# A change to a kernel

A Trainium2 kernel in raw Bass. Each change is traced through the code before it is run; then its result is given, and at the end why.

## The inputs

From the reference program:

~~~python
kernel_name = 'mk_adaln_ffn_d1_seqx_r2_c5e9a0'
~~~

The reference program's inputs, by name, type and shape:

~~~text
x: float32 [8, 512, 2048]
itok_B_6_15: int32 [8]
L0_cond_base_weight: float32 [2048, 2048]
L0_cond_base_bias: float32 [2048]
L0_cond_lora_A_w: float32 [32, 16, 2048]
L0_cond_lora_B_w: float32 [32, 2048, 16]
L0_ffn_Wq: float32 [64, 2048]
L0_ffn_Wr: float32 [48, 64]
L0_ffn_aux_keys: float32 [512, 64]
L0_ffn_aux_values: float32 [512, 2048]
L0_ffn_Wvd: float32 [128, 2048]
L0_ffn_Wvu: float32 [2048, 128]
L0_ffn_Wu1: float32 [512, 2048]
L0_ffn_bu1: float32 [512]
L0_ffn_Wu2: float32 [1, 512]
L0_ffn_bu2: float32 [1]
L0_ffn_gate_w1: float32 []
L0_ffn_gate_bias: float32 []
L0_ffn_log_rel: float32 [512]
~~~

## The kernel

This version passes the check below. Parts that the changes do not touch are left out, as marked.

~~~python
import concourse.bass as bass
from concourse import mybir
from contextlib import ExitStack
P = 128
D = 2048
KT = D // P
NB = 8
S = 512
TT = S // P
RANK = 16
REP = 3
KL = REP * 2 * RANK
BOT = 64
RDIM = 48
SLOTS = 512
VB = 128
FU = D // 4
FT = FU // P
NTOK = NB * S
WCOL = D + BOT
WHALF = D // 2
NXR = 8
NTILES = NB * KT
SENTINEL = -3.0e38
MASKED = -1.0e30
# ... lines 26 to 45 left out
):
    f32 = mybir.dt.float32
    f32r = mybir.dt.float32r
    ALU = mybir.AluOpType
    ACT = mybir.ActivationFunctionType
    AX = mybir.AxisListType
    h_dram = nc.dram_tensor("h_dram", (NB, KT, P, S), f32, kind="Internal").ap()
    r_dram = nc.dram_tensor("r_dram", (NB, KT, P, S), f32, kind="Internal").ap()
    ctx = ExitStack()
    with ctx:
        def sb(name, shape, dt=f32):
            return ctx.enter_context(nc.sbuf_tensor(name, shape, dt))
        def sem(name):
            return ctx.enter_context(nc.semaphore(name))
        def wait(eng, semaphore, value):
            if isinstance(value, int) and value <= 0:
                return
            eng.wait_ge(semaphore, value)
        xh = sb("xh", [P, KT, S], f32r)
        xl = sb("xl", [P, KT, S], f32r)
        xraw = sb("xraw", [P, NXR, S])
        wraw = sb("wraw", [P, 2, WHALF + BOT])
        wsp = sb("wsp", [P, 2, 2 * WCOL], f32r)
        ids_sb = sb("ids_sb", [1, NB], mybir.dt.int32)
        a_raw = sb("a_raw", [P, KT, RANK])
        a_sp = sb("a_sp", [P, KT, REP, 2, RANK], f32r)
        b_raw = sb("b_raw", [KL, S])
        b_sp = sb("b_sp", [KL, TT, S], f32r)
        ax_sp = sb("ax_sp", [KL, S], f32r)
        stage = sb("stage", [P, 4, S])
        h_sp = sb("h_sp", [P, 2, 2, S], f32r)
        sq = sb("sq", [P, S])
        sum_h = sb("sum_h", [P, S])
        sum_hh = sb("sum_hh", [P, S])
        qa = sb("qa", [P, S], f32r)
        qb = sb("qb", [P, S], f32r)
        rep = sb("rep", [P, S])
        att = sb("att", [P, S])
        wt_sp = sb("wt_sp", [P, 2, TT, P], f32r)
        g_a = sb("g_a", [P, SLOTS], f32r)
        g_b = sb("g_b", [P, SLOTS], f32r)
        k_a = sb("k_a", [P, SLOTS], f32r)
        k_b = sb("k_b", [P, SLOTS], f32r)
        v_sp = sb("v_sp", [P, 2, TT, VB], f32r)
        z_all = sb("z_all", [P, NB, S])
        ident = sb("ident", [P, P])
        ones = sb("ones", [P, P])
        bias_sb = sb("bias_sb", [P, KT])
        bu1_sb = sb("bu1_sb", [P, FT])
        wu2_sb = sb("wu2_sb", [P, FT])
# ... lines 96 to 118 left out
        diag = sum_hh
        zg = sq
        z_sp = wsp[:, 1, 0:2 * S].rearrange("p (a s) -> p a s", a=2)
        wvu_hi = wsp[:, 0, 0:D]
        wvu_lo = wsp[:, 0, WCOL + BOT:WCOL + BOT + D]
        r_last = [xraw[:, 4 + o, :] for o in range(4)] + [xraw[:, o, :] for o in range(4)] \
            + [z_all[:, b, :] for b in range(NB - 1)] + [rep[:]]
        h_in = xraw[:, 0:4, :]
        r_in = xraw[:, 4:8, :]
        wvd_sb = z_all[:, 4:8, :].rearrange("p b (k v) -> p (b k) v", v=VB)
        values_in = z_all[:, 0:4, :]
        keys_sb = stage[0:BOT, 0, :]
        rk_sb = stage[0:RDIM, 1, :]
        wr_sb = stage[0:RDIM, 2, 0:BOT]
        wrt_sb = stage[0:BOT, 3, 0:RDIM]
        bank = [ctx.enter_context(nc.psum_tensor(f"bank{i}", [P, 512], f32)) for i in range(8)]
        main_ps = bank[0:2]
        q_ps, lora_ps, sc_ps, at_ps, wt_ps, z_ps = bank[2:8]
        stat_ps = z_ps[:, P:P + 2 * TT]
        aux_last = [bank[4], bank[5], bank[0], bank[1]]
        u_ps = [bank[0], bank[1], bank[3], bank[2]]
        aux_ps = bank[4:6]
        gate_ps = bank[6]
        learned_ps = bank[7][:, 0:TT]
        mean_ps = bank[7][:, 8:9]
        ids_in = sem("ids_in")
        keys_in = sem("keys_in")
        small_in = sem("small_in")
        wvd_in = sem("wvd_in")
        values_ready = [sem(f"values_ready{i}") for i in range(4)]
# ... lines 149 to 154 left out
        setup_act = sem("setup_act")
        setup_dve = sem("setup_dve")
        vslice_used = sem("vslice_used")
        xh_ready = sem("xh_ready")
# ... lines 159 to 163 left out
        al_ready = sem("al_ready")
        bh_ready = sem("bh_ready")
        bl_ready = sem("bl_ready")
        lora_done = sem("lora_done")
        axh_ready = sem("axh_ready")
        ax_ready = sem("ax_ready")
        main_done = sem("main_done")
        h_ready = sem("h_ready")
        sq_ready = sem("sq_ready")
# ... lines 173 to 192 left out
        wt_done = sem("wt_done")
        wth_ready = sem("wth_ready")
        wtl_ready = sem("wtl_ready")
        z_done = sem("z_done")
        z_ready = sem("z_ready")
        mstep = sem("mstep")
        ln_ready = sem("ln_ready")
# ... lines 200 to 214 left out
        SUB = ALU.subtract
        TOPK_STEPS = 5
        GATE_STEPS = 9
        LATE_SLICE = 12
        WVU_STEPS = (6, 9)
        QUERY_STEP = [4, 4, 5, 5]
        AUX_AT = {k: [] for k in range(KT)}
        for i in range(KT):
            AUX_AT[6 + i // 2 if i < 14 else i - 1].append(i)
        STEP_OF = {o: k for k, os in AUX_AT.items() for o in os}
        block = ctx.enter_context(nc.Block())
        @block.sync
        def _(sp):
            sp.dma_start(ids_sb[:], ids).then_inc(ids_in, 16)
            def load_x(b, k):
                sp.dma_start(xraw[:, k % NXR, :], x[b, k]).then_inc(raw_in[k % NXR], 16)
            def load_w(tile, half):
                n0, n1 = (0, WHALF) if half == 0 else (WHALF, WCOL)
                sp.dma_start(wraw[:, half, 0:n1 - n0], w[tile, :, n0:n1]).then_inc(w_in[half], 16)
            def adapter(b):
                return sp.value_load(ids_sb[0:1, bass.ds(b, 1)], min_val=0, max_val=lora_a.shape[0] - 1)
            def load_b(b, c):
                which = adapter(b)
                wait(sp, bl_ready, b * TT + c)
                for r in range(2 * REP):
                    sp.dma_start(b_raw[r * RANK:(r + 1) * RANK, :], lora_b[which, c]).then_inc(b_in, 16)
            for k in range(NXR // 2):
                load_x(0, k)
# ... lines 243 to 253 left out
            load_b(0, 0)
            sp.dma_start(keys_sb, keys_t).then_inc(keys_in, 16)
            sp.dma_start(wr_sb, wr).then_inc(keys_in, 16)
            sp.dma_start(wrt_sb, wr_t).then_inc(keys_in, 16)
            sp.dma_start(rep[BOT:BOT + 1, :], log_rel).then_inc(keys_in, 16)
            sp.dma_start(rep[96:97, :], log_rel).then_inc(keys_in, 16)
            sp.dma_start(bias_sb[:], base_bias).then_inc(small_in, 16)
            sp.dma_start(bu1_sb[:], bu1).then_inc(small_in, 16)
            sp.dma_start(wu2_sb[:], wu2).then_inc(small_in, 16)
            for dst, src in ((bu2_sb, bu2), (gw_sb, gate_w1), (gb_sb, gate_bias)):
                sp.dma_start(dst[:], src.broadcast_to([P, 1])).then_inc(small_in, 16)
            def row(b, last, values=False):
                for o in range(KT):
                    n = b * KT + o
                    if values:
                        if o == 0:
                            sp.dma_start(wvd_sb, wvd_t).then_inc(wvd_in, 16)
                        wait(sp, vslice_used, o - 4 + 1)
                        sp.dma_start(values_in[:, o % 4, :], values_t[o]).then_inc(values_ready[o % 4], 16)
                    tile = (o + 1) % KT if not (last and o == KT - 1) else KT
                    for half in range(2):
                        wait(sp, wl_ready, 2 * n + half + 1)
                        load_w(tile, half)
                    if o == 1 and not last:
                        which = adapter(b + 1)
                        wait(sp, al_ready, b + 1)
                        sp.dma_start(a_raw[:], lora_a[which]).then_inc(a_in, 16)
                    if o % TT == 1 and not (last and o > KT - TT):
                        load_b(b + (o // TT + 1) // TT, (o // TT + 1) % TT)
                    if o == 2:
                        for k in range(NXR):
                            wait(sp, xl_ready, b * KT + k + NXR + 1)
                            load_x(b + 1, k)
                for k in range(NXR, KT):
                    wait(sp, xl_ready, (b + 1) * KT + k - NXR + 1)
                    load_x(b + 1, k)
# ... lines 290 to 312 left out
            def row2(c, h_row, r_row):
                for k in range(KT):
                    if h_row:
                        if isinstance(c, int) and c == 0 and k < 4:
                            sp.wait_ge(xl_ready, NB * KT + 8 + k + 1)
                        else:
                            wait(sp, hl_ready, NTILES + c * KT + k - 4 + 1)
                        sp.dma_start(h_in[:, k % 4, :], h_dram[c, k]).then_inc(raw_in[k % 4], 16)
                    if r_row:
                        for o in range(KT):
                            if (k == 4 if o < 4 else k == min(KT - 1, STEP_OF[o - 4] + 3)):
                                load_r(c - 1, o)
# ... lines 325 to 337 left out
        def _(pool):
            filled = ((ones[:], 1.0), (ident[:], 0.0), (qb[BOT:P, :].bitcast(f32), 1.0),
                      (g_b[BOT:P, :].bitcast(f32), 0.0), (k_b[BOT:P, :].bitcast(f32), 0.0))
            for i, (tile, value) in enumerate(filled):
                wait(pool, consts, i)
                pool.memset(tile, value).then_inc(consts, 1)
            pool.wait_ge(consts, 5)
            pool.affine_select(out=ident[:], in_=ident[:], compare_op=ALU.not_equal, fill=1.0, base=0,
                               pattern=[[-1, P]], channel_multiplier=1).then_inc(consts, 1)
        @block.scalar
        def _(act):
            def to_hi(dst, src):
                return act.activation(dst, src, ACT.Copy)
            def split_x_hi(b, k):
                wait(act, raw_in[k % NXR], 16 * (2 * b + k // NXR + 1))
                wait(act, x_used, (b - 1) * KT + k + 1)
                wait(act, r_ready, (b - 1) * KT + k + 1)
                to_hi(xh[:, k, :], xraw[:, k % NXR, :]).then_inc(xh_ready, 1)
            def split_w_hi(m, slot, halves):
                for half in halves:
                    n = WHALF + half * BOT
                    wait(act, w_in[half], 16 * (m + 1))
                    if half == 0:
                        wait(act, h_used, m - 1)
                    to_hi(wsp[:, slot, half * WHALF:half * WHALF + n], wraw[:, half, 0:n])\
                        .then_inc(wh_ready, 1)
            def split_a_hi(b):
                wait(act, a_in, 16 * (b + 1))
                wait(act, lora_done, b)
                for r in range(REP):
                    last = to_hi(a_sp[:, :, r, 0, :], a_raw[:])
                last.then_inc(ah_ready, 1)
            def exp_tile(i):
                wait(act, topk, TOPK_STEPS * (i + 1))
                act.activation(att[:], att[:], ACT.Exp, bias=nmax[:], accum_out=esum[:])\
                    .then_inc(exp_ready, 1)
            def wt_hi(i):
                wait(act, wt_done, i + 1)
                wait(act, z_done, i)
                to_hi(wt_sp[:, 0, :, :], wt_ps[:].rearrange("p (s t) -> p s t", s=TT))\
                    .then_inc(wth_ready, 1)
            def z_copy(b, t):
                wait(act, z_done, b * TT + t + 1)
                act.activation(z_all[:, b, t * P:(t + 1) * P], z_ps[:, 0:P], ACT.Copy)\
                    .then_inc(z_ready, 1)
            def query_hi(b):
                wait(act, h_used, (b + 1) * KT)
                wait(act, wgt_ready, b * TT)
                wait(act, wt_done, b * TT)
                act.activation(att[0:BOT, :], q_ps[BOT:P, :], ACT.Copy).then_inc(qt_ready, 1)
                wait(act, qf_ready, b + 1)
                wait(act, scores_done, b * TT)
                act.activation(qa[0:BOT, :], rep[0:BOT, :], ACT.Copy).then_inc(qh_ready, 1)
                act.activation(qb[0:BOT, :], rep[0:BOT, :], ACT.Copy).then_inc(qh_ready, 1)
            def router_key_product():
                act.wait_ge(setup_pe, 1)
                act.activation(rk_sb, main_ps[1][0:RDIM, :], ACT.Copy).then_inc(setup_act, 1)
            def factors_hi():
                act.wait_ge(keys_in, 80)
                act.wait_ge(setup_pe, 2)
                act.activation(att[0:BOT, :], q_ps[0:BOT, :], ACT.Copy, scale=float(RDIM) ** -0.5)
                act.activation(sq[0:BOT, :], keys_sb, ACT.Copy, scale=float(BOT) ** -0.5)\
                    .then_inc(setup_act, 1)
                act.wait_ge(setup_act, 2)
                act.wait_ge(consts, 6)
                for dst_a, dst_b, src in ((g_a, g_b, att), (k_a, k_b, sq)):
                    to_hi(dst_a[0:BOT, :], src[0:BOT, :])
                    to_hi(dst_a[BOT:P, :], src[0:BOT, :])
                    to_hi(dst_b[BOT:BOT + 1, :], rep[BOT:BOT + 1, :])
                    to_hi(dst_b[96:97, :], rep[96:97, :]).then_inc(setup_act, 1)
                act.wait_ge(small_in, 96)
                act.activation(gb_half[:], gb_sb[:], ACT.Copy, scale=0.5)
                act.activation(gw_half[:], gw_sb[:], ACT.Copy, scale=0.5)
                act.activation(bu2_half[:], bu2_sb[:], ACT.Copy, scale=0.5)
            def values_hi():
                act.wait_ge(vslice_used, KT)
                for s in range(TT):
                    last = to_hi(v_sp[:, 0, s, :], bank[4 + s][:, 0:VB])
                last.then_inc(setup_act, 1)
            act.wait_ge(consts, 1)
            act.activation(nmax[:], ones[:, 0:1], ACT.Copy)
            for k in range(KT):
                split_x_hi(0, k)
# ... lines 421 to 424 left out
            def store_h(b, o):
                act.dma_start(h_dram[b, o], stage[:, o % 2, :]).then_inc(h_out[o % 2], 16)
            def store_r(b, o):
                wait(act, r_ready, b * KT + o + 1)
                act.dma_start(r_dram[b, o], stage[:, 2 + o % 2, :]).then_inc(r_out[o % 2], 16)
            def row(b, first, last):
                wait(act, lora_done, b + 1)
                wait(act, main_done, b * KT)
                to_hi(ax_sp[:], lora_ps[0:KL, :]).then_inc(axh_ready, 1)
                for o in range(KT):
                    n = b * KT + o
                    t = o // TT
                    if not first and o % TT == 3:
                        wt_hi((b - 1) * TT + t)
                    if o == KT - 1:
                        for k in range(LATE_SLICE if last else KT - 1):
                            split_x_hi(b + 1, k)
                    if o % TT == 0:
                        wait(act, b_in, 2 * REP * 16 * (b * TT + t + 1))
                        wait(act, main_done, b * KT)
                        to_hi(b_sp[:, t, :], b_raw[:]).then_inc(bh_ready, 1)
                    if o < KT - 1:
                        split_w_hi(n + 1, (o + 1) % 2, (0, 1))
                    if o == 0 and not first:
                        query_hi(b - 1)
                    if not first and o % TT == 1:
                        exp_tile((b - 1) * TT + t)
                    if o == 2 and not last:
                        split_a_hi(b + 1)
                    if first and o == 0:
                        factors_hi()
                    slot = o % 2
                    wait(act, main_done, n + 1)
                    wait(act, hl_ready, n - 1)
                    wait(act, h_out[slot], 16 * (b * (KT // 2) + o // 2))
                    act.activation(stage[:, slot, :], main_ps[slot][:], ACT.Identity,
                                   bias=bias_sb[:, o:o + 1]).then_inc(h_ready, 1)
                    wait(act, h_used, n - 1)
                    wait(act, h_ready, n + 1)
                    to_hi(h_sp[:, slot, 0, :], stage[:, slot, :]).then_inc(hh_ready, 1)
                    if o == KT - 1 and not last:
                        split_w_hi(n + 1, 0, (0,))
                        split_x_hi(b + 1, KT - 1)
                        split_w_hi(n + 1, 0, (1,))
                    wait(act, s2_ready, n)
                    if first and o == 0:
                        act.wait_ge(setup_dve, 2)
                    act.activation(sq[:], stage[:, slot, :], ACT.Square).then_inc(sq_ready, 1)
                    store_h(b, o)
                    if o > 0:
                        store_r(b, o - 1)
                    if not first and o % TT == 3:
                        z_copy(b - 1, t)
                store_r(b, KT - 1)
            row(0, True, False)
            values_hi()
            row(1, False, False)
            with act.Fori(2, NB - 1) as b:
                row(b, False, False)
            row(NB - 1, False, True)
            def h_hi(c, k):
                m = c * KT + k
                wait(act, raw_in[k % 4], 16 * (2 * (NB + 1) + c * (KT // 4) + k // 4 + 1))
                wait(act, h_used, NTILES + m - 1)
                to_hi(h_sp[:, k % 2, 0, :], h_in[:, k % 4, :]).then_inc(hh_ready, 1)
            def gelus(c):
                wait(act, acc_step, c * FT)
# ... lines 492 to 498 left out
            def store_out(c, o):
                wait(act, out_ready, c * KT + o + 1)
                act.dma_start(out[c, o], stage[:, o % 4, :]).then_inc(out_in[o % 4], 16)
            def gate_act(c, k):
                if k == 2:
                    wait(act, learned_done, c + 1)
                    wait(act, gate_step, GATE_STEPS * c)
                    act.activation(sg[:], learned_ps, ACT.Tanh, bias=bu2_half[:], scale=0.5)\
                        .then_inc(tanh_ready, 1)
                if k == 3:
                    wait(act, gate_step, GATE_STEPS * c + 5)
                    act.activation(gt[:], un[:], ACT.Tanh, bias=gb_half[:], scale=gw_half[:])\
                        .then_inc(tanh_ready, 1)
                if k == 5:
                    wait(act, zg_ready, c + 1)
                    wait(act, aux_done, c * KT)
                    to_hi(z_sp[:, 0, :], zg[:]).then_inc(zgh_ready, 1)
            def row2(c, u_row, aux_row, first=False):
                for k in range(KT):
                    if u_row:
                        h_hi(c, k)
                    if first:
                        if k == 0:
                            query_hi(NB - 1)
                        if k < KT - LATE_SLICE:
                            split_x_hi(NB, LATE_SLICE + k)
                        if k in WVU_STEPS:
                            split_w_hi(NTILES, 0, (WVU_STEPS.index(k),))
                        if k % 3 == 1 and k > 1:
                            wt_hi((NB - 1) * TT + k // 3 - 1)
                        if k % 3 == 2 and k > 2:
                            z_copy(NB - 1, k // 3 - 1)
                        if k % 3 == 2 and k < 12:
                            exp_tile((NB - 1) * TT + k // 3)
                        if k == 14:
                            wait(act, mstep, 4)
                            act.activation(norm_t[:], var_t[:], ACT.Ln, bias=1.0).then_inc(ln_ready, 1)
                    if aux_row:
                        if k == 0:
                            gelus(c - 1)
                        gate_act(c - 1, k)
                        for o in AUX_AT[k]:
                            if o > 0:
                                store_out(c - 1, o - 1)
                if aux_row:
                    store_out(c - 1, KT - 1)
# ... lines 545 to 550 left out
        def _(dve):
            def lo(dst, src, hi):
                return dve.tensor_tensor(dst, src, hi.bitcast(f32), SUB)
            def split_x_lo(b, k):
                wait(dve, xh_ready, b * KT + k + 1)
                lo(xl[:, k, :], xraw[:, k % NXR, :], xh[:, k, :]).then_inc(xl_ready, 1)
            def split_w_lo(m, slot, halves=(0, 1)):
                if 0 in halves:
                    wait(dve, wh_ready, 2 * m + 1)
                    lo(wsp[:, slot, WCOL + BOT:WCOL + BOT + WHALF], wraw[:, 0, 0:WHALF],
                       wsp[:, slot, 0:WHALF]).then_inc(wl_ready, 1)
                if 1 in halves:
                    wait(dve, wh_ready, 2 * m + 2)
                    lo(wsp[:, slot, WCOL:WCOL + BOT], wraw[:, 1, WHALF:WHALF + BOT], wsp[:, slot, D:WCOL])
                    lo(wsp[:, slot, WCOL + BOT + WHALF:2 * WCOL], wraw[:, 1, 0:WHALF],
                       wsp[:, slot, WHALF:D]).then_inc(wl_ready, 1)
            def split_a_lo(b):
                wait(dve, ah_ready, b + 1)
                for r in range(REP):
                    last = lo(a_sp[:, :, r, 1, :], a_raw[:], a_sp[:, :, r, 0, :])
                last.then_inc(al_ready, 1)
            def carry():
                dve.memset(carrier[:], 0.0)
            def top_eight(i):
                selected(i)
                masked(i)
            def selected(i):
                wait(dve, scores_done, i + 1)
                carry()
                dve.max(top8[:], sc_ps[:]).then_inc(topk, 1)
                wait(dve, topk, TOPK_STEPS * i + 1)
                carry()
                dve.match_replace(rep[:], top8[:], sc_ps[:], SENTINEL).then_inc(topk, 1)
            def masked(i):
                wait(dve, topk, TOPK_STEPS * i + 2)
                dve.tensor_scalar(rep[:], rep[:], SENTINEL, MASKED, ALU.not_equal, ALU.mult)\
                    .then_inc(topk, 1)
                wait(dve, topk, TOPK_STEPS * i + 3)
                wait(dve, wt_done, i)
                dve.tensor_tensor(att[:], at_ps[:], rep[:], ALU.add).then_inc(topk, 1)
                wait(dve, topk, TOPK_STEPS * i + 4)
                dve.tensor_reduce(nmax[:], att[:], AX.X, ALU.max, negate=True).then_inc(topk, 1)
            def normalise(i):
                wait(dve, exp_ready, i + 1)
                dve.reciprocal(rsum[:], esum[:]).then_inc(rsum_ready, 1)
                wait(dve, rsum_ready, i + 1)
                dve.tensor_scalar(att[:], att[:], rsum[:], None, ALU.mult).then_inc(wgt_ready, 1)
            def wt_lo(i):
                wait(dve, wth_ready, i + 1)
                lo(wt_sp[:, 1, :, :], wt_ps[:].rearrange("p (s t) -> p s t", s=TT), wt_sp[:, 0, :, :])\
                    .then_inc(wtl_ready, 1)
            def query_lo(b):
                wait(dve, qt_ready, b + 1)
                dve.tensor_tensor(rep[0:BOT, :], q_ps[0:BOT, :], att[0:BOT, :], ALU.add)\
                    .then_inc(qf_ready, 1)
                wait(dve, qh_ready, 2 * b + 1)
                wait(dve, qf_ready, b + 1)
                lo(qa[BOT:P, :], rep[0:BOT, :], qa[0:BOT, :]).then_inc(qab_ready, 1)
            def copy_stats(b):
                wait(dve, stats_done, b + 1)
                dve.tensor_copy(stats[:, b, :, :], stat_ps.rearrange("p (a t) -> p a t", a=2))\
                    .then_inc(stats_ready, 1)
            def factors_lo():
                dve.wait_ge(setup_act, 3)
                lo(g_b[0:BOT, :], att[0:BOT, :], g_a[0:BOT, :])
                lo(g_b[96:97, :], rep[96:97, :], g_b[96:97, :]).then_inc(setup_dve, 1)
                dve.wait_ge(setup_act, 4)
                lo(k_b[0:BOT, :], sq[0:BOT, :], k_a[0:BOT, :])
                lo(k_b[96:97, :], rep[96:97, :], k_b[96:97, :]).then_inc(setup_dve, 1)
            def values_lo():
                dve.wait_ge(setup_act, 5)
                for s in range(TT):
                    last = lo(v_sp[:, 1, s, :], bank[4 + s][:, 0:VB], v_sp[:, 0, s, :])
                last.then_inc(setup_dve, 1)
            for k in range(KT):
                split_x_lo(0, k)
                if k == 2:
                    split_a_lo(0)
            split_w_lo(0, 0)
            def row(b, first, last):
                wait(dve, axh_ready, b + 1)
                lo(ax_sp[2 * RANK:4 * RANK, :], lora_ps[2 * RANK:4 * RANK, :],
                   ax_sp[2 * RANK:4 * RANK, :]).then_inc(ax_ready, 1)
                for o in range(KT):
                    n = b * KT + o
                    t = o // TT
                    slot = o % 2
                    if not first and o % TT == 1:
                        top_eight((b - 1) * TT + t)
                    if not first and o % TT == 3:
                        wt_lo((b - 1) * TT + t)
                    if o == KT - 1:
                        for k in range(LATE_SLICE if last else KT - 1):
                            split_x_lo(b + 1, k)
                    if o % TT == 0:
                        wait(dve, bh_ready, b * TT + t + 1)
                        lo(b_sp[4 * RANK:KL, t, :], b_raw[4 * RANK:KL, :], b_sp[4 * RANK:KL, t, :])\
                            .then_inc(bl_ready, 1)
                    if o < KT - 1:
                        split_w_lo(n + 1, (o + 1) % 2)
                    if o == 0 and not first:
                        copy_stats(b - 1)
                        query_lo(b - 1)
                    if not first and o % TT == 1:
                        normalise((b - 1) * TT + t)
                    if o == 2 and not last:
                        split_a_lo(b + 1)
                    if first and o == 0:
                        factors_lo()
                    h_tile = stage[:, slot, :]
                    r_tile = stage[:, 2 + slot, :]
                    wait(dve, h_ready, n + 1)
                    wait(dve, r_out[slot], 16 * (b * (KT // 2) + o // 2))
                    dve.tensor_tensor(r_tile, h_tile, xl[:, o, :].bitcast(f32), ALU.add)\
                        .then_inc(rx_ready, 1)
                    wait(dve, rx_ready, n + 1)
                    dve.tensor_tensor(r_tile, r_tile, xh[:, o, :].bitcast(f32), ALU.add)\
                        .then_inc(r_ready, 1)
                    if o == KT - 1 and not last:
                        split_w_lo(n + 1, 0, (0,))
                        split_x_lo(b + 1, KT - 1)
                    if o == 0:
                        wait(dve, stats_done, b)
                        dve.tensor_copy(sum_h[:], h_tile).then_inc(s1_ready, 1)
                    else:
                        wait(dve, s1_ready, n)
                        dve.tensor_tensor(sum_h[:], sum_h[:], h_tile, ALU.add).then_inc(s1_ready, 1)
                    wait(dve, hh_ready, n + 1)
                    lo(h_sp[:, slot, 1, :], h_tile, h_sp[:, slot, 0, :]).then_inc(hl_ready, 1)
                    if o == KT - 1 and not last:
                        split_w_lo(n + 1, 0, (1,))
                    wait(dve, sq_ready, n + 1)
                    if o == 0:
                        dve.tensor_copy(sum_hh[:], sq[:]).then_inc(s2_ready, 1)
                    else:
                        wait(dve, s2_ready, n)
                        dve.tensor_tensor(sum_hh[:], sum_hh[:], sq[:], ALU.add).then_inc(s2_ready, 1)
            row(0, True, False)
            values_lo()
# ... lines 690 to 713 left out
            def gate_dve(c, k):
# ... lines 715 to 751 left out
                if k == 4:
                    wait(dve, gate_done, c + 1)
                    wait(dve, zgl_ready, c)
                    dve.tensor_tensor(zg[:], gate_ps[:], z_all[:, c, :], ALU.mult).then_inc(zg_ready, 1)
                if k == 5:
                    wait(dve, zgh_ready, c + 1)
                    lo(z_sp[:, 1, :], zg[:], z_sp[:, 0, :]).then_inc(zgl_ready, 1)
            def add_out_last(o):
                c = NB - 1
# ... lines 761 to 775 left out
            def row2(c, u_row, aux_row, first=False):
                for k in range(KT):
                    if u_row:
                        m = NTILES + c * KT + k
                        wait(dve, hh_ready, m + 1)
                        lo(h_sp[:, k % 2, 1, :], h_in[:, k % 4, :], h_sp[:, k % 2, 0, :])\
                            .then_inc(hl_ready, 1)
                    if first:
                        if k == 0:
                            copy_stats(NB - 1)
                            query_lo(NB - 1)
                        if k < KT - LATE_SLICE:
                            split_x_lo(NB, LATE_SLICE + k)
                        if k == 3:
                            variances()
                        if k in WVU_STEPS:
                            split_w_lo(NTILES, 0, (WVU_STEPS.index(k),))
                        if k % 3 == 1 and k > 1:
                            wt_lo((NB - 1) * TT + k // 3 - 1)
                        if k % 3 == 1 and k < 12:
                            selected((NB - 1) * TT + k // 3)
                        if k % 3 == 2 and k < 12:
                            masked((NB - 1) * TT + k // 3)
                        if k % 3 == 0 and k > 0 and k < 13:
                            normalise((NB - 1) * TT + k // 3 - 1)
                        if k == 15:
                            mean_of_logs()
                            for i in range(2):
                                dve.wait_ge(h_out[i], 16 * NTILES // 2)
                                dve.wait_ge(r_out[i], 16 * NTILES // 2)
                    if aux_row:
                        gate_dve(c - 1, k)
                        for o in AUX_AT[k]:
                            if u_row:
                                add_out(c - 1, o)
                            else:
                                add_out_last(o)
# ... lines 813 to 818 left out
        def _(pe):
            def router_keys():
                pe.wait_ge(keys_in, 80)
                pe.matmul(main_ps[1][0:RDIM, :], wrt_sb, keys_sb, start=True, stop=True)\
                    .then_inc(setup_pe, 1)
            def router_factor():
                pe.wait_ge(setup_act, 1)
                pe.matmul(q_ps[0:BOT, :], wr_sb, rk_sb, start=True, stop=True).then_inc(setup_pe, 1)
            def values_pass(k):
                if k == 0:
                    pe.wait_ge(wvd_in, 16)
                pe.wait_ge(values_ready[k % 4], 16 * (k // 4 + 1))
                for s in range(TT):
                    last = pe.matmul(bank[4 + s][:, 0:VB], values_in[:, k % 4, s * P:(s + 1) * P],
                                     wvd_sb[:, k, :], start=(k == 0), stop=(k == KT - 1))
                last.then_inc(vslice_used, 1)
            def lora_a_pass(b):
                wait(pe, al_ready, b + 1)
                wait(pe, ax_ready, b)
                for k in range(KT):
                    wait(pe, xl_ready, b * KT + k + 1)
                    a_k = a_sp[:, k, :, :, :].rearrange("p r a n -> p (r a n)")
                    pe.matmul(lora_ps[0:KL, :], a_k, xh[:, k, :], start=(k == 0), stop=False)
                    last = pe.matmul(lora_ps[0:KL, :], a_k, xl[:, k, :], start=False, stop=(k == KT - 1))
                last.then_inc(lora_done, 1)
            def query_pass(n, o):
                slot = o % 2
                wait(pe, hl_ready, n + 1)
                wq = wsp[:, slot, D:D + 2 * BOT]
                pe.matmul(q_ps[:], wq, h_sp[:, slot, 0, :], start=(o == 0), stop=False)
                pe.matmul(q_ps[:], wq, h_sp[:, slot, 1, :], start=False, stop=(o == KT - 1)).then_inc(h_used, 1)
            def stats_pass(b):
                wait(pe, s2_ready, (b + 1) * KT)
                wait(pe, z_ready, b * TT)
                for i, s in enumerate((sum_h, sum_hh)):
                    for t in range(TT):
                        last = pe.matmul(stat_ps[:, i * TT + t:i * TT + t + 1], s[:, t * P:(t + 1) * P],
                                         ones[:, 0:1], start=True, stop=True)
                last.then_inc(stats_done, 1)
            def scores(b, t):
                i = b * TT + t
                if t == 0:
                    wait(pe, qab_ready, b + 1)
                    wait(pe, qh_ready, 2 * b + 2)
                wait(pe, topk, TOPK_STEPS * i)
                tok = slice(t * P, (t + 1) * P)
                pe.matmul(sc_ps[:], qa[:, tok], g_a[:], start=True, stop=False)
                pe.matmul(sc_ps[:], qb[:, tok], g_b[:], start=False, stop=True)
                pe.matmul(at_ps[:], qa[:, tok], k_a[:], start=True, stop=False)
                pe.matmul(at_ps[:], qb[:, tok], k_b[:], start=False, stop=True).then_inc(scores_done, 1)
            def transposes(i):
                wait(pe, wgt_ready, i + 1)
                wait(pe, wtl_ready, i)
                for s in range(TT):
                    last = pe.transpose(wt_ps[:, s * P:(s + 1) * P], att[:, s * P:(s + 1) * P], ident[:])
                last.then_inc(wt_done, 1)
            def z_pass(b, t):
                i = b * TT + t
                wait(pe, wtl_ready, i + 1)
                wait(pe, z_ready, i)
                if t == 0:
                    wait(pe, stats_ready, b + 1)
                parts = [(0, 0), (0, 1), (1, 0)]
                for s in range(TT):
                    for j, (v, m) in enumerate(parts):
                        last = pe.matmul(z_ps[:, 0:P], v_sp[:, v, s, :], wt_sp[:, m, s, :],
                                         start=(s == 0 and j == 0), stop=(s == TT - 1 and j == 2))
                last.then_inc(z_done, 1)
            lora_a_pass(0)
            router_keys()
            def row(b, first, last):
                for o in range(KT):
                    n = b * KT + o
                    t = o // TT
                    slot = o % 2
                    acc_ps = main_ps[slot][:]
                    if not first and o % TT == 1:
                        scores(b - 1, t)
                    if not first and o % TT == 3:
                        transposes((b - 1) * TT + t)
                    wait(pe, h_ready, n - 1)
                    for k in range(KT):
                        if k % (KT // 2) == 0:
                            wait(pe, wl_ready, 2 * n + k // (KT // 2) + 1)
                        w_hi = wsp[:, slot, k * P:(k + 1) * P]
                        w_lo = wsp[:, slot, WCOL + BOT + k * P:WCOL + BOT + (k + 1) * P]
                        pe.matmul(acc_ps, w_hi, xh[:, k, :], start=(k == 0), stop=False)
                        pe.matmul(acc_ps, w_hi, xl[:, k, :], start=False, stop=False)
                        last_k = pe.matmul(acc_ps, w_lo, xh[:, k, :], start=False, stop=False)
                        if o == KT - 1:
                            last_k.then_inc(x_used, 1)
                        if first and o == 0 and k == 8:
                            router_factor()
                        if k == QUERY_STEP[o % TT] and not (first and o == 0):
                            if o == 1:
                                wait(pe, qf_ready, b)
                                if first:
                                    pe.wait_ge(setup_act, 2)
                            query_pass(n - 1, (o - 1) % KT)
                            if o == 0:
                                stats_pass(b - 1)
                    if o == 0:
                        wait(pe, ax_ready, b + 1)
                    if o % TT == 0:
                        wait(pe, bl_ready, b * TT + t + 1)
                    pe.matmul(acc_ps, b_sp[:, t, (o % TT) * P:(o % TT + 1) * P], ax_sp[:],
                              start=False, stop=True).then_inc(main_done, 1)
                    if first:
                        values_pass(o)
                    if not first and o % TT == 3:
                        z_pass(b - 1, t)
                if not last:
                    lora_a_pass(b + 1)
                if first:
                    pe.wait_ge(setup_dve, 3)
            row(0, True, False)
            row(1, False, False)
            with pe.Fori(2, NB - 1) as b:
                row(b, False, False)
            row(NB - 1, False, True)
            def u1_pass(c, k):
                m0 = NTILES + c * KT + k
                slot = k % 2
                wait(pe, hl_ready, m0 + 1)
                if isinstance(c, int) and c == 0:
                    pe.wait_ge(xl_ready, NB * KT + k + 1)
                for m in range(FT):
                    if k == 0:
                        if isinstance(c, int) and c == 0:
                            if m == 0:
                                pe.wait_ge(h_ready, NTILES)
                            if m == 3:
                                pe.wait_ge(qf_ready, NB)
                        else:
                            wait(pe, gelu_ready, (c - 1) * FT + m + 1)
                    f = slice(m * P, (m + 1) * P)
                    pe.matmul(u_ps[m][:], xh[:, k, f], h_sp[:, slot, 0, :], start=(k == 0), stop=False)
                    pe.matmul(u_ps[m][:], xh[:, k, f], h_sp[:, slot, 1, :], start=False, stop=False)
                    last = pe.matmul(u_ps[m][:], xl[:, k, f], h_sp[:, slot, 0, :], start=False,
                                     stop=(k == KT - 1))
                    if k == KT - 1 and m < FT - 1:
                        last.then_inc(u_done, 1)
                last.then_inc(h_used, 1)
# ... lines 962 to 968 left out
            def gate_pass(c):
                wait(pe, gate_step, GATE_STEPS * (c + 1))
                wait(pe, zg_ready, c)
                pe.matmul(gate_ps[:], ones[:], diag[:], start=True, stop=True).then_inc(gate_done, 1)
            def aux_pass(c, o, banks):
                if o == 0:
                    wait(pe, zgl_ready, c + 1)
                if banks is aux_ps or o < 2:
                    wait(pe, out_ready, c * KT + o - 1)
                elif o >= 4:
                    wait(pe, out_ready, c * KT + o - 3)
                ps = banks[o % len(banks)][:]
                f = slice(o * P, (o + 1) * P)
                pe.matmul(ps, wvu_hi[:, f], z_sp[:, 0, :], start=True, stop=False)
                pe.matmul(ps, wvu_hi[:, f], z_sp[:, 1, :], start=False, stop=False)
                pe.matmul(ps, wvu_lo[:, f], z_sp[:, 0, :], start=False, stop=True).then_inc(aux_done, 1)
            def row2(c, u_row, aux_row, first=False):
                for k in range(KT):
                    if first and k == 0:
                        query_pass(NTILES - 1, KT - 1)
                        stats_pass(NB - 1)
                    if first and k % 3 == 1 and k > 1:
                        transposes((NB - 1) * TT + k // 3 - 1)
                    if first and k % 3 == 1 and k < 12:
                        scores(NB - 1, k // 3)
                    if aux_row:
                        if k == 2:
                            learned_pass(c - 1)
                        if k == 4:
                            gate_pass(c - 1)
                        for o in AUX_AT[k]:
                            aux_pass(c - 1, o, aux_ps if u_row else aux_last)
                    if u_row:
                        u1_pass(c, k)
                    if first and k % 3 == 1 and k > 1:
                        z_pass(NB - 1, k // 3 - 1)
                    if first and k == KT - 1:
                        pe.wait_ge(z_ready, NB * TT)
                        pe.wait_ge(mstep, 5)
                        pe.matmul(mean_ps, ones[:], rowsum[:], start=True, stop=True).then_inc(mean_done, 1)
            row2(0, True, False, first=True)
            row2(1, True, True)
            with pe.Fori(2, NB) as c:
                row2(c, True, True)
            row2(NB, False, True)
def kernel(**inputs):
    import numpy as np
    import concourse.bacc as bacc
    from concourse.bass_utils import run_bass_kernel_spmd
    def arr(name):
        return np.asarray(inputs[name])
# ... lines 1020 to 1029 left out
    given = {
# ... lines 1031 to 1033 left out
        "base_bias": arr("L0_cond_base_bias").reshape(KT, P).T,
        "lora_a": lora_a.reshape(na, RANK, KT, P).transpose(0, 3, 2, 1),
        "lora_b": arr("L0_cond_lora_B_w").reshape(na, TT, S, RANK).transpose(0, 1, 3, 2),
        "wr": arr("L0_ffn_Wr"),
        "wr_t": arr("L0_ffn_Wr").T,
# ... lines 1039 to 1050 left out
    for name, a in given.items():
        a = np.ascontiguousarray(a)
        arrays[f"in_{name}"] = a
        args.append(nc.dram_tensor(f"in_{name}", a.shape, mybir.dt.from_np(a.dtype), kind="ExternalInput").ap())
    out_t = nc.dram_tensor("out_0", (NB, KT, P, S), mybir.dt.float32, kind="ExternalOutput").ap()
# ... lines 1056 to 1060 left out
~~~

## The check

Each version is built for the chip and then run in the instruction-level simulator with its race detector on. The run must end, and the outputs must be finite and agree with the reference within bounds. A version can fail by a data race, a semaphore race, a deadlock, NaN or inf, wrong values, a read of memory that it has not written, or a refusal by the build. The simulator fills memory that was never written with NaN and refuses most reads of bytes that still belong to an earlier tile.

## Change 1, to the kernel above

~~~diff
--- before.py
+++ after.py
@@ -70,7 +70,7 @@
         a_raw = sb("a_raw", [P, KT, RANK])
         a_sp = sb("a_sp", [P, KT, REP, 2, RANK], f32r)
         b_raw = sb("b_raw", [KL, S])
-        b_sp = sb("b_sp", [KL, TT, S], f32r)
+        b_sp = sb("b_sp", [KL, 2, S], f32r)
         ax_sp = sb("ax_sp", [KL, S], f32r)
         stage = sb("stage", [P, 4, S])
         h_sp = sb("h_sp", [P, 2, 2, S], f32r)
@@ -81,7 +81,7 @@
         qb = sb("qb", [P, S], f32r)
         rep = sb("rep", [P, S])
         att = sb("att", [P, S])
-        wt_sp = sb("wt_sp", [P, 2, TT, P], f32r)
+        wt_sp = sb("wt_sp", [P, 2, TT, 2, P], f32r)
         g_a = sb("g_a", [P, SLOTS], f32r)
         g_b = sb("g_b", [P, SLOTS], f32r)
         k_a = sb("k_a", [P, SLOTS], f32r)
@@ -134,7 +134,7 @@
         bank = [ctx.enter_context(nc.psum_tensor(f"bank{i}", [P, 512], f32)) for i in range(8)]
         main_ps = bank[0:2]
         q_ps, lora_ps, sc_ps, at_ps, wt_ps, z_ps = bank[2:8]
-        stat_ps = z_ps[:, P:P + 2 * TT]
+        stat_ps = z_ps[:, 2 * P:2 * P + 2 * TT]
         aux_last = [bank[4], bank[5], bank[0], bank[1]]
         u_ps = [bank[0], bank[1], bank[3], bank[2]]
         aux_ps = bank[4:6]
@@ -371,14 +371,16 @@
                 wait(act, topk, TOPK_STEPS * (i + 1))
                 act.activation(att[:], att[:], ACT.Exp, bias=nmax[:], accum_out=esum[:])\
                     .then_inc(exp_ready, 1)
-            def wt_hi(i):
+            def wt_hi(b, t):
+                i = b * TT + t
                 wait(act, wt_done, i + 1)
-                wait(act, z_done, i)
-                to_hi(wt_sp[:, 0, :, :], wt_ps[:].rearrange("p (s t) -> p s t", s=TT))\
+                if t % 2 == 0:
+                    wait(act, z_done, b * (TT // 2) + t // 2)
+                to_hi(wt_sp[:, 0, :, t % 2, :], wt_ps[:].rearrange("p (s t) -> p s t", s=TT))\
                     .then_inc(wth_ready, 1)
             def z_copy(b, t):
-                wait(act, z_done, b * TT + t + 1)
-                act.activation(z_all[:, b, t * P:(t + 1) * P], z_ps[:, 0:P], ACT.Copy)\
+                wait(act, z_done, b * (TT // 2) + t // 2 + 1)
+                act.activation(z_all[:, b, (t - 1) * P:(t + 1) * P], z_ps[:, 0:2 * P], ACT.Copy)\
                     .then_inc(z_ready, 1)
             def query_hi(b):
                 wait(act, h_used, (b + 1) * KT)
@@ -392,15 +394,16 @@
             def router_key_product():
                 act.wait_ge(setup_pe, 1)
                 act.activation(rk_sb, main_ps[1][0:RDIM, :], ACT.Copy).then_inc(setup_act, 1)
-            def factors_hi():
+            def factors():
                 act.wait_ge(keys_in, 80)
                 act.wait_ge(setup_pe, 2)
                 act.activation(att[0:BOT, :], q_ps[0:BOT, :], ACT.Copy, scale=float(RDIM) ** -0.5)
-                act.activation(sq[0:BOT, :], keys_sb, ACT.Copy, scale=float(BOT) ** -0.5)\
+                act.activation(rep[0:BOT, :], keys_sb, ACT.Copy, scale=float(BOT) ** -0.5)\
                     .then_inc(setup_act, 1)
                 act.wait_ge(setup_act, 2)
+            def factors_hi():
                 act.wait_ge(consts, 6)
-                for dst_a, dst_b, src in ((g_a, g_b, att), (k_a, k_b, sq)):
+                for dst_a, dst_b, src in ((g_a, g_b, att), (k_a, k_b, rep)):
                     to_hi(dst_a[0:BOT, :], src[0:BOT, :])
                     to_hi(dst_a[BOT:P, :], src[0:BOT, :])
                     to_hi(dst_b[BOT:BOT + 1, :], rep[BOT:BOT + 1, :])
@@ -435,14 +438,14 @@
                     n = b * KT + o
                     t = o // TT
                     if not first and o % TT == 3:
-                        wt_hi((b - 1) * TT + t)
+                        wt_hi(b - 1, t)
                     if o == KT - 1:
                         for k in range(LATE_SLICE if last else KT - 1):
                             split_x_hi(b + 1, k)
                     if o % TT == 0:
                         wait(act, b_in, 2 * REP * 16 * (b * TT + t + 1))
-                        wait(act, main_done, b * KT)
-                        to_hi(b_sp[:, t, :], b_raw[:]).then_inc(bh_ready, 1)
+                        wait(act, main_done, n - TT)
+                        to_hi(b_sp[:, t % 2, :], b_raw[:]).then_inc(bh_ready, 1)
                     if o < KT - 1:
                         split_w_hi(n + 1, (o + 1) % 2, (0, 1))
                     if o == 0 and not first:
@@ -452,6 +455,8 @@
                     if o == 2 and not last:
                         split_a_hi(b + 1)
                     if first and o == 0:
+                        factors()
+                    if first and o == 2:
                         factors_hi()
                     slot = o % 2
                     wait(act, main_done, n + 1)
@@ -467,13 +472,11 @@
                         split_x_hi(b + 1, KT - 1)
                         split_w_hi(n + 1, 0, (1,))
                     wait(act, s2_ready, n)
-                    if first and o == 0:
-                        act.wait_ge(setup_dve, 2)
                     act.activation(sq[:], stage[:, slot, :], ACT.Square).then_inc(sq_ready, 1)
                     store_h(b, o)
                     if o > 0:
                         store_r(b, o - 1)
-                    if not first and o % TT == 3:
+                    if not first and o % TT == 3 and t % 2 == 1:
                         z_copy(b - 1, t)
                 store_r(b, KT - 1)
             row(0, True, False)
@@ -525,8 +528,8 @@
                         if k in WVU_STEPS:
                             split_w_hi(NTILES, 0, (WVU_STEPS.index(k),))
                         if k % 3 == 1 and k > 1:
-                            wt_hi((NB - 1) * TT + k // 3 - 1)
-                        if k % 3 == 2 and k > 2:
+                            wt_hi(NB - 1, k // 3 - 1)
+                        if k in (8, 14):
                             z_copy(NB - 1, k // 3 - 1)
                         if k % 3 == 2 and k < 12:
                             exp_tile((NB - 1) * TT + k // 3)
@@ -595,9 +598,10 @@
                 dve.reciprocal(rsum[:], esum[:]).then_inc(rsum_ready, 1)
                 wait(dve, rsum_ready, i + 1)
                 dve.tensor_scalar(att[:], att[:], rsum[:], None, ALU.mult).then_inc(wgt_ready, 1)
-            def wt_lo(i):
-                wait(dve, wth_ready, i + 1)
-                lo(wt_sp[:, 1, :, :], wt_ps[:].rearrange("p (s t) -> p s t", s=TT), wt_sp[:, 0, :, :])\
+            def wt_lo(b, t):
+                wait(dve, wth_ready, b * TT + t + 1)
+                lo(wt_sp[:, 1, :, t % 2, :], wt_ps[:].rearrange("p (s t) -> p s t", s=TT),
+                   wt_sp[:, 0, :, t % 2, :])\
                     .then_inc(wtl_ready, 1)
             def query_lo(b):
                 wait(dve, qt_ready, b + 1)
@@ -615,7 +619,7 @@
                 lo(g_b[0:BOT, :], att[0:BOT, :], g_a[0:BOT, :])
                 lo(g_b[96:97, :], rep[96:97, :], g_b[96:97, :]).then_inc(setup_dve, 1)
                 dve.wait_ge(setup_act, 4)
-                lo(k_b[0:BOT, :], sq[0:BOT, :], k_a[0:BOT, :])
+                lo(k_b[0:BOT, :], rep[0:BOT, :], k_a[0:BOT, :])
                 lo(k_b[96:97, :], rep[96:97, :], k_b[96:97, :]).then_inc(setup_dve, 1)
             def values_lo():
                 dve.wait_ge(setup_act, 5)
@@ -638,13 +642,13 @@
                     if not first and o % TT == 1:
                         top_eight((b - 1) * TT + t)
                     if not first and o % TT == 3:
-                        wt_lo((b - 1) * TT + t)
+                        wt_lo(b - 1, t)
                     if o == KT - 1:
                         for k in range(LATE_SLICE if last else KT - 1):
                             split_x_lo(b + 1, k)
                     if o % TT == 0:
                         wait(dve, bh_ready, b * TT + t + 1)
-                        lo(b_sp[4 * RANK:KL, t, :], b_raw[4 * RANK:KL, :], b_sp[4 * RANK:KL, t, :])\
+                        lo(b_sp[4 * RANK:KL, t % 2, :], b_raw[4 * RANK:KL, :], b_sp[4 * RANK:KL, t % 2, :])\
                             .then_inc(bl_ready, 1)
                     if o < KT - 1:
                         split_w_lo(n + 1, (o + 1) % 2)
@@ -655,7 +659,7 @@
                         normalise((b - 1) * TT + t)
                     if o == 2 and not last:
                         split_a_lo(b + 1)
-                    if first and o == 0:
+                    if first and o == 2:
                         factors_lo()
                     h_tile = stage[:, slot, :]
                     r_tile = stage[:, 2 + slot, :]
@@ -791,7 +795,7 @@
                         if k in WVU_STEPS:
                             split_w_lo(NTILES, 0, (WVU_STEPS.index(k),))
                         if k % 3 == 1 and k > 1:
-                            wt_lo((NB - 1) * TT + k // 3 - 1)
+                            wt_lo(NB - 1, k // 3 - 1)
                         if k % 3 == 1 and k < 12:
                             selected((NB - 1) * TT + k // 3)
                         if k % 3 == 2 and k < 12:
@@ -849,7 +853,7 @@
                 pe.matmul(q_ps[:], wq, h_sp[:, slot, 1, :], start=False, stop=(o == KT - 1)).then_inc(h_used, 1)
             def stats_pass(b):
                 wait(pe, s2_ready, (b + 1) * KT)
-                wait(pe, z_ready, b * TT)
+                wait(pe, z_ready, b * (TT // 2))
                 for i, s in enumerate((sum_h, sum_hh)):
                     for t in range(TT):
                         last = pe.matmul(stat_ps[:, i * TT + t:i * TT + t + 1], s[:, t * P:(t + 1) * P],
@@ -873,15 +877,14 @@
                     last = pe.transpose(wt_ps[:, s * P:(s + 1) * P], att[:, s * P:(s + 1) * P], ident[:])
                 last.then_inc(wt_done, 1)
             def z_pass(b, t):
-                i = b * TT + t
-                wait(pe, wtl_ready, i + 1)
-                wait(pe, z_ready, i)
-                if t == 0:
+                wait(pe, wtl_ready, b * TT + t + 1)
+                wait(pe, z_ready, b * (TT // 2) + t // 2)
+                if t == 1:
                     wait(pe, stats_ready, b + 1)
                 parts = [(0, 0), (0, 1), (1, 0)]
                 for s in range(TT):
                     for j, (v, m) in enumerate(parts):
-                        last = pe.matmul(z_ps[:, 0:P], v_sp[:, v, s, :], wt_sp[:, m, s, :],
+                        last = pe.matmul(z_ps[:, 0:2 * P], v_sp[:, v, s, :], wt_sp[:, m, s, :, :],
                                          start=(s == 0 and j == 0), stop=(s == TT - 1 and j == 2))
                 last.then_inc(z_done, 1)
             lora_a_pass(0)
@@ -921,11 +924,11 @@
                         wait(pe, ax_ready, b + 1)
                     if o % TT == 0:
                         wait(pe, bl_ready, b * TT + t + 1)
-                    pe.matmul(acc_ps, b_sp[:, t, (o % TT) * P:(o % TT + 1) * P], ax_sp[:],
+                    pe.matmul(acc_ps, b_sp[:, t % 2, (o % TT) * P:(o % TT + 1) * P], ax_sp[:],
                               start=False, stop=True).then_inc(main_done, 1)
                     if first:
                         values_pass(o)
-                    if not first and o % TT == 3:
+                    if not first and o % TT == 3 and t % 2 == 1:
                         z_pass(b - 1, t)
                 if not last:
                     lora_a_pass(b + 1)
@@ -1000,10 +1003,10 @@
                             aux_pass(c - 1, o, aux_ps if u_row else aux_last)
                     if u_row:
                         u1_pass(c, k)
-                    if first and k % 3 == 1 and k > 1:
+                    if first and k in (7, 13):
                         z_pass(NB - 1, k // 3 - 1)
                     if first and k == KT - 1:
-                        pe.wait_ge(z_ready, NB * TT)
+                        pe.wait_ge(z_ready, NB * TT // 2)
                         pe.wait_ge(mstep, 5)
                         pe.matmul(mean_ps, ones[:], rowsum[:], start=True, stop=True).then_inc(mean_done, 1)
             row2(0, True, False, first=True)
~~~

### Trace

Step 1. Hunks in order.
- `b_sp` shrinks from [KL, 4, S] to [KL, 2, S].
- `wt_sp` grows to [P, 2, TT, 2, P], with a tile-parity axis.
- `stat_ps` moves to columns 256:264 of bank 7.
- `wt_hi` takes (b, t), waits on `z_done` for even t only, and writes parity t % 2. `z_copy` copies 256 columns, with halved counts.
- `factors_hi` is split into `factors` (att, and rep[0:64] instead of sq) and `factors_hi`.
- Act row: new `wt_hi` call, `b_sp` parity with `main_done` at n - TT, `factors` at o == 0, `factors_hi` at o == 2, the `setup_dve` wait removed, `z_copy` on odd t only.
- Act row2: `wt_hi`, and `z_copy` at k 8 and 14.
- DVE: `wt_lo` parity, `k_b` from rep, `b_sp` parity, `factors_lo` at o == 2, the row2 call.
- PE: `stats_pass` count, `z_pass` 256 wide, `b_sp` parity, `z_pass` on odd t and at k 7 and 13, final wait `NB * TT // 2`.

Step 2. Space. `b_sp` goes from 4·512·4 = 8192 to 4096 bytes per partition. `wt_sp` goes from 2·4·128·4 = 4096 to 8192. The net change is 0, so the fit is unchanged.

Step 3. Does `b_sp` with two slots lose a live slice? At o % 4 == 0 act writes slot t % 2 after `wait(act, main_done, n - TT)`. The previous tenant is the slice two groups back, read by tiles n-8 to n-5.
- n = 0: the wait is -4 and is skipped; nothing was there.
- n = 8: slot 0 was used by tiles 0 to 3; the wait is 4, which means tiles 0 to 3 are done.
- n = 16 (row 1, t = 0): the tenant is row 0, t = 2, tiles 8 to 11; the wait is 12.
- n = 124: the tenant is tiles 116 to 119; the wait is 120.

DVE overwrites rows 64:96 after `bh_ready`, and PE waits `bl_ready, b * TT + t + 1`. Act had already waited `main_done` at n in the previous trip, so no cycle is added inside a row. Across rows the same holds, since row b's act passed `main_done` for all earlier tiles. Slots hold.

Step 4. Can a parity of `wt_sp` be overwritten while `z_pass` reads it? There are two passes per batch, so `z_done` reaches 2b+1 after (b, 1) and 2b+2 after (b, 3). `wt_hi(b, 0)` waits 2b, so every earlier pass is done. `wt_hi(b, 1)` has no such wait, but it follows (b, 0) on act, whose wait held act itself, and no pass is issued between them. `wt_hi(b, 2)` waits 2b+1, which is the pass over parities 0 and 1. For b = 7, t = 2 at k = 10 that is 15, incremented by PE's pass at k = 7. DVE's `wt_lo` follows `wth_ready`, so it inherits the order. Those waits close it.

Step 5. Does `z_pass` see both parities written? It waits `wtl_ready, b * TT + t + 1`: for (0, 1) it is 2 and for (0, 3) it is 4. Each `wt_lo` increments once in DVE order, after `wt_hi`. Thus hi and lo of both parities precede the first read. `wt_ps` is reused by `transposes(i)` after `wtl_ready, i`, by which time act and DVE have both read it.

Step 6. Operand shapes. The moving operand `wt_sp[:, m, s, :, :]` is [128, 2, 128], 256 elements contiguous in the partition. The output `z_ps[:, 0:2 * P]` is 256 fp32, 1 KiB of one bank, below the 512-column limit. The element counts agree; the stationary `v_sp[:, v, s, :]` is unchanged. Column p·128+tok lands at tile parity p, and `z_copy` sends 0:256 to `(t - 1) * P:(t + 1) * P`: 0:256 for t = 1 and 256:512 for t = 3. The values are in place. The Trainium skill does not say whether a 3-D moving pattern against a 2-D output needs anything more; the encoding takes step/count pairs, so it is expressible.
The split writes `wt_sp[:, 0, :, t % 2, :]` are [128, 4, 128] with a step, matching the rearranged `wt_ps`. A same-width bitcast of a stepped slice already occurs with `a_sp[:, :, r, 0, :]`.

Step 7. Bank 7 traffic: can stats, z matmuls and the copies meet? `stat_ps` is at 256:264, outside 0:256. The Trainium skill's PSUM page says a starting matmul clears bits for the whole bank but not data, and that two engines on one bank and quadrant collide.
- `stats_pass(b)` waits `z_ready, 2b`; copies for batches before b number 2b, so act has left the bank.
- `copy_stats(b)` reads after `stats_done`; `z_pass(b, 1)`, the first for that batch, waits `stats_ready, b + 1`.
- `z_pass(b, 3)` waits `z_ready, 2b + 1`, so the copy of the first half is done.
- `z_copy(b, 3)` waits `z_done` 2b+2.

No accumulation group is interrupted: `stats_pass` comes at o == 0 and z passes at o = 7 and 15. At the end, `NB * TT // 2` = 16 equals the total of copies. `learned_ps` and `mean_ps` come after that wait on PE.

Step 8. Do row2 trips pair up? PE transposes at k = 4, 7, 10, 13 are t = 0 to 3. The passes at 7 and 13 give k // 3 - 1 = 1 and 3. Act copies at 8 and 14 give 1 and 3, waiting `z_done` 15 and 16. No wait precedes its producer in a circle.

Step 9. The split factors. `factors` at o == 0 waits `keys_in` 80 and `setup_pe` 2, then writes att[0:64] and rep[0:64] and waits `setup_act` 2. `keys_sb` lives in stage slot 0; act's own h write to it comes after that wait. DVE's r write to stage slot 2 (`wr_sb`) needs `h_ready` 1, after `factors`, hence after the router matmul. PE's first `query_pass` still waits `setup_act` 2 before overwriting `q_ps`.
The rep rows 64 and 96 come by DMA counted in `keys_in`; rep[0:64] does not overlap them. Between o = 0 and o = 2 of row 0 the printed code writes neither att nor rep, because `query_hi`, `query_lo`, `top_eight`, `exp_tile` and `normalise` are all under `not first`.

Step 10. Removed `act.wait_ge(setup_dve, 2)`: what did it guard? It guarded sq against Square while DVE read the keys there. DVE now reads `rep[0:BOT, :]`, so Square harms nothing. But att is also read by `factors_lo`, now at o == 2: could `query_hi(0)` overwrite att too early? It waits `h_used` 16, whose last increment comes from `query_pass(15, 15)` in PE's row 1, and PE ended row 0 with `pe.wait_ge(setup_dve, 3)`. So `factors_lo` is done. rep[0:64] is next written by DVE's `query_lo(0)`, later on the same queue and after `qt_ready`, hence also after act's reads of rep.

Step 11. Late factors: are `g_a`, `g_b`, `k_a`, `k_b` ready for `scores(0, 0)`? PE has passed `setup_dve` 3, and DVE had waited `setup_act` 4, so both halves precede. Counts on `setup_act` remain 1, 2, 3, 4, then 5 in `values_hi`. At o == 2 act runs `factors_hi` before waiting on `main_done` 3, and DVE waits only for it, so there is no cycle.

Step 12. Left out: lines in `gate_dve`, `load_r`, `load_r_last`, `variances` and others could hold waits on `z_ready` or `z_done`; none is visible and none is guessed.

Step 13. Weighing. No fault appears in the printed lines. The riskiest new access is the two-parity `wt_sp` read by the 256-wide `z_pass`; overwriting is closed by `wait(act, z_done, b * (TT // 2) + t // 2)`. The att reuse is closed by PE's `setup_dve` wait. Residual doubt lies in the 3-D moving operand and the hidden waits. The forecast is a pass.

Verdict before the run: it passes the check (chance of passing: 84 in 100).

### Result

The version passed the check.

## Why change 1 passed

A near version failed with a data race:

~~~text
RaceCondition: Single-core race (core 0)
WRITE(stage) without proper synchronization with prior op READ(stage) which is Activation instruction #29, but this WRITE is only synchronized with Activation instructions through #25.
Prior Instruction I-1611 : ACT Activation out=[dt.float32@rep_set:[[512, 64], [1, 512]]] in=[dt.float32@stage_set:[[2048, 64], [1, 512]], 0, 0.125, 0] func=ActivationFunctionType.Copy  update:S[setup_act]++1
[cut]
~~~

From that version to this one:

~~~diff
--- before.py
+++ after.py
@@ -401,6 +401,6 @@
                 act.activation(rep[0:BOT, :], keys_sb, ACT.Copy, scale=float(BOT) ** -0.5)\
                     .then_inc(setup_act, 1)
+                act.wait_ge(setup_act, 2)
             def factors_hi():
-                act.wait_ge(setup_act, 2)
                 act.wait_ge(consts, 6)
                 for dst_a, dst_b, src in ((g_a, g_b, att), (k_a, k_b, rep)):
~~~

`keys_sb` is `stage[0:BOT, 0, :]`, slot 0 of `stage`. At o == 0 `factors()` reads it for the `rep[0:BOT, :]` copy; in the same trip `act.activation(stage[:, slot, :], main_ps[slot][:], ACT.Identity, ...)` overwrites slot 0. What keeps this right is `act.wait_ge(setup_act, 2)` as the last line of `factors`: the copy is the increment that brings `setup_act` to 2.

Nothing else supplies that order. Before the slot 0 write, the `hl_ready` and `h_out` waits are skipped as non-positive, and `main_done` 1 comes from PE's tile 0, which waits through `router_factor` only for `setup_act` 1.

The near version has the wait at the head of `factors_hi`, called at o == 2, so it arrives after the slot 0 write. Its message names the read: an ACT Copy from `stage` into `rep`, scale 0.125, 64 partitions by 512, incrementing `setup_act`. The writer, synchronized only through Activation #25 where the read is #29, is not named; in the printed code only the o == 0 Identity activation writes slot 0 between that read and the moved wait.

The rule is inferred from the message, with the writer taken as that activation: the detector does not count two conflicting activations on act as ordered by their program order; it takes a wait or an explicit drain. Whether the overlap would harm a chip was not run.

The trace in hindsight. Step 9 decided it: "act's own h write to it comes after that wait" is exactly the order that the near version loses, though step 13 ranked the `wt_sp` read as the riskiest access. Step 6 left open whether the 3-D moving operand is accepted with a 2-D output; the pass settles that for the build and the simulator. Step 12 left unseen waits in omitted lines open; the pass shows that none broke this check.

To carry over. When a block is split and its second part runs in a later trip, check that the wait for the first part's read stays ahead of the next write to the aliased buffer, even when one engine does both.
